# Expert FFN blocks widened from 256 to 384 slots, with the second product's two weight halves in one matmul and the PSUM banks, waits and table layout redone to match

A Trainium2 kernel in raw Bass, reviewed for correctness before it was run.

## The reference

~~~python
import numpy as np
import jax
import jax.numpy as jnp
def _softmax(x, axis=-1):
    return jax.nn.softmax(x, axis=axis)
def _gelu(x):
    return jax.nn.gelu(x, approximate=True)
def _silu(x):
    return jax.nn.silu(x)
def _sigmoid(x):
    return jax.nn.sigmoid(x)
def _layernorm(x, axis=-1, eps=1e-05):
    m = jnp.mean(x, axis=axis, keepdims=True)
    v = jnp.var(x, axis=axis, keepdims=True)
    return (x - m) / jnp.sqrt(v + eps)
def _scatter_add(tgt, idx, src, axis=0):
    return tgt.at[idx].add(src)
def _segment_sum(src, seg, n):
    return jax.ops.segment_sum(src, seg, n)
kernel_name = 'mk_adaln_ffn_d1_seqx_r4_cf9f3c'
def setup_inputs(seed: int=0):
    np.random.seed(seed)
    _w = jnp.asarray
    def _rec_inputs():
        import jax
        import jax.numpy as jnp
        _rk = jax.random.key(seed)
        x = -0.000125 + 0.9999 * jax.random.normal(jax.random.fold_in(_rk, 1), (128, 64, 256), jnp.float32)
        _lenS = 64 - jax.random.randint(jax.random.fold_in(_rk, 7), (128,), 0, max(1, 64 // 4) + 1, jnp.int32)
        _lenS2 = 64 - jax.random.randint(jax.random.fold_in(_rk, 8), (128,), 0, max(1, 64 // 4) + 1, jnp.int32)
        cond_1024 = 0.00513981 + 1.0024 * jax.random.normal(jax.random.fold_in(_rk, 11), (128, 256), jnp.float32)
        return (x, cond_1024)
    x, cond_1024 = _rec_inputs()
    def _L0_cond_setup():
        import jax, jax.numpy as jnp
        import numpy as np
        IN_FEATURES = 256
        OUT_FEATURES = 256
        BATCH = 32
        SEQ = 256
        EPS = 1e-08
        key = jax.random.key(seed)
        k1, k2, k3 = jax.random.split(key, 3)
        Efou = jax.random.normal(k1, (BATCH, SEQ, IN_FEATURES), dtype=jnp.float32)
        y = jax.random.normal(k2, (BATCH, IN_FEATURES), dtype=jnp.float32)
        weight = jax.random.normal(k3, (IN_FEATURES, OUT_FEATURES), dtype=jnp.float32)
        return {'Efou': Efou, 'y': y, 'weight': weight}
    _L0_cond_all = _L0_cond_setup()
    _L0_cond_in = {k: v for k, v in _L0_cond_all.items() if k in ('weight',)}
    del _L0_cond_all
    def _L0_ffn_setup():
        import jax, jax.numpy as jnp
        import numpy as np
        TOP_K = 2
        CAP_FACTOR = 1.25
        def _gelu(x):
            return 0.5 * x * (1.0 + jnp.tanh(jnp.sqrt(2.0 / jnp.pi) * (x + 0.044715 * x ** 3)))
        key = jax.random.key(seed)
        ks = jax.random.split(key, 6)
        B, S, D, F, E = (4, 512, 256, 1024, 8)
        return {'hidden_states': jax.random.normal(ks[0], (B, S, D), dtype=jnp.float32), 'wr': jax.random.normal(ks[1], (E, D), dtype=jnp.float32) * 0.02, 'w1': jax.random.normal(ks[2], (E, D, F), dtype=jnp.float32) * 0.02, 'b1': jnp.zeros((E, F), dtype=jnp.float32), 'w2': jax.random.normal(ks[3], (E, F, D), dtype=jnp.float32) * 0.02, 'b2': jnp.zeros((E, D), dtype=jnp.float32)}
    _L0_ffn_all = _L0_ffn_setup()
    _L0_ffn_in = {k: v for k, v in _L0_ffn_all.items() if k in ('wr', 'w1', 'b1', 'w2', 'b2')}
    del _L0_ffn_all
    return {'x': x, 'cond_1024': cond_1024, 'L0_cond_weight': _L0_cond_in['weight'], 'L0_ffn_wr': _L0_ffn_in['wr'], 'L0_ffn_w1': _L0_ffn_in['w1'], 'L0_ffn_b1': _L0_ffn_in['b1'], 'L0_ffn_w2': _L0_ffn_in['w2'], 'L0_ffn_b2': _L0_ffn_in['b2']}
def reference(x, cond_1024, L0_cond_weight, L0_ffn_wr, L0_ffn_w1, L0_ffn_b1, L0_ffn_w2, L0_ffn_b2):
    import jax
    import jax.numpy as jnp
    def _L0_cond_ref(Efou, y, weight):
        import jax, jax.numpy as jnp
        import numpy as np
        IN_FEATURES = 256
        OUT_FEATURES = 256
        BATCH = 32
        SEQ = 256
        EPS = 1e-08
        scale = 1.0 / np.sqrt(np.float32(weight.shape[0]))
        ys = y * scale
        d = jax.lax.rsqrt(jnp.einsum('bi,io->bo', ys * ys, weight * weight) + EPS)
        out = jnp.einsum('bsi,io->bso', Efou * ys[:, None, :], weight) * d[:, None, :]
        return out
    def _L0_ffn_ref(hidden_states, wr, w1, b1, w2, b2):
        import jax, jax.numpy as jnp
        import numpy as np
        TOP_K = 2
        CAP_FACTOR = 1.25
        def _gelu(x):
            return 0.5 * x * (1.0 + jnp.tanh(jnp.sqrt(2.0 / jnp.pi) * (x + 0.044715 * x ** 3)))
        B, S, D = hidden_states.shape
        E = wr.shape[0]
        x = hidden_states.reshape(-1, D)
        T = x.shape[0]
        logits = x @ wr.T
        vals, idx = jax.lax.top_k(logits, TOP_K)
        sparse = jnp.full((T, E), -jnp.inf, dtype=logits.dtype)
        sparse = sparse.at[jnp.arange(T)[:, None], idx].set(vals)
        gating = jax.nn.softmax(sparse, axis=-1)
        cap = max(8, int(max(1, T * TOP_K // E) * CAP_FACTOR))
        mask = (idx[:, :, None] == jnp.arange(E)).any(axis=1)
        pos = jnp.cumsum(mask.astype(jnp.int32), axis=0) - 1
        keep = mask & (pos < cap)
        slot = jnp.where(keep, pos, cap)
        e_grid = jnp.broadcast_to(jnp.arange(E)[None, :], (T, E))
        t_grid = jnp.broadcast_to(jnp.arange(T)[:, None], (T, E))
        dispatch = jnp.full((E, cap + 1), T, dtype=jnp.int32)
        dispatch = dispatch.at[e_grid, slot].set(t_grid)[:, :cap]
        x_pad = jnp.concatenate([x, jnp.zeros((1, D), x.dtype)], axis=0)
        g_pad = jnp.concatenate([gating, jnp.zeros((1, E), gating.dtype)], axis=0)
        xg = x_pad[dispatch]
        h = _gelu(jnp.einsum('ecd,edf->ecf', xg, w1) + b1[:, None, :])
        y = jnp.einsum('ecf,efd->ecd', h, w2) + b2[:, None, :]
        g = g_pad[dispatch, jnp.arange(E)[:, None]]
        wy = y * g[..., None]
        out = jax.ops.segment_sum(wy.reshape(-1, D), dispatch.reshape(-1), num_segments=T + 1)[:T]
        return out.reshape(B, S, D)
    x = x + _L0_ffn_ref(_L0_cond_ref(x, cond_1024, L0_cond_weight), L0_ffn_wr, L0_ffn_w1, L0_ffn_b1, L0_ffn_w2, L0_ffn_b2)
    return x
_drawn_inputs = setup_inputs
def setup_inputs(seed=0):
    import zlib
    import numpy as np
    out = dict(_drawn_inputs(seed))
    spreads = {'L0_ffn_b1': (0.0, 0.305), 'L0_ffn_b2': (0.0, 0.1)}
    factors = {}
    for name, (base, spread) in spreads.items():
        noise = np.random.default_rng([zlib.crc32(name.encode()), seed]).standard_normal(out[name].shape)
        drawn = base * np.exp(spread * noise) if base else spread * noise
        out[name] = jnp.asarray(drawn.astype(out[name].dtype))
    for name, factor in factors.items():
        out[name] = (out[name] * factor).astype(out[name].dtype)
    return out
~~~

## The kernel before

This version passed the check below.

Parts that the change does not touch are left out, as marked.

~~~python
from contextlib import ExitStack
import numpy as np
import concourse.bass as bass
from concourse import mybir
F32 = mybir.dt.float32
F32R = mybir.dt.float32r
BF16 = mybir.dt.bfloat16
I32 = mybir.dt.int32
ALU = mybir.AluOpType
ACT = mybir.ActivationFunctionType
AX_X = mybir.AxisListType.X
P = 128
B, S, D = 128, 64, 256
E, F, TOP_K = 8, 1024, 2
T = B * S
CAP = max(8, int(max(1, T * TOP_K // E) * 1.25))
KC = D // P
FC = F // P
EPS = 1e-8
TILES = 4
ROWS = TILES * P
GROUPS = T // ROWS
GB = ROWS // S
SUBS = 2
SLOTS = SUBS * P
BLOCKS = CAP // SLOTS
LEAST = 4
LAG = 3
TILES_E = CAP // P
COLS = E * TILES_E + SUBS
TABLE = P * COLS
RING = 4
OPEN = 2
assert CAP % SLOTS == 0 and ROWS == 512 and T % (4 * ROWS) == 0
WCOLS = KC * F
PIECE = 512
PIECES = 2 * WCOLS // PIECE
PAD = SUBS * P
NO_SLOT = float(1 << 22)
BIG = 3.0e38
def build(nc, x, cond, w, wr_t, w1, b1_t, w2, b2, ident, tri, expert_low, slot_base, token_ids,
          plan_consts, empty_table, out):
    hidden = nc.dram_tensor("hidden", [T + PAD, D], F32, kind="Internal").ap()
    table = nc.dram_tensor("table", [TABLE, 2], I32, kind="Internal").ap()
    x_rows = x.rearrange("b s d -> (b s) d").rearrange("(g j p) d -> g p j d", j=TILES, p=P)
    out_rows = out[0:T, :].rearrange("(g j p) d -> g p j d", j=TILES, p=P)
    hidden_rows = hidden[0:T, :].rearrange("(g j p) d -> g p j d", j=TILES, p=P)
# ... lines 48 to 50 left out
    with ExitStack() as ctx:
        def sb(name, shape, dt=F32):
            return ctx.enter_context(nc.sbuf_tensor("sb_" + name, shape, dt))
        def sem(name):
            return ctx.enter_context(nc.semaphore(name))
        bank = [ctx.enter_context(nc.psum_tensor(f"bank{i}", [P, 512], F32)) for i in range(8)]
# ... lines 57 to 60 left out
        low_sb = sb("expert_low", [P, E])
        base_sb = sb("slot_base", [P, E])
        ids_sb = sb("ids", [P, T // P], I32)
        cond_sb = sb("cond", [P, D])
        w_sb = sb("w", [P, KC, D])
        wsq_sb = sb("wsq", [P, KC, D])
        wr_sb = sb("wr", [P, KC, E])
        b1_sb = sb("b1", [P, E * FC])
        b2_sb = sb("b2", [P, E * D])
        warm_sb = sb("warm", [P, 1])
# ... lines 71 to 85 left out
        x_sb = [sb(f"x{u}", [P, TILES, D]) for u in range(2)]
        xs_t = sb("xs_t", [P, KC, ROWS])
        hid_t = sb("hid_t", [P, KC, ROWS])
        hid_sb = [sb(f"hid{u}", [P, TILES, D]) for u in range(2)]
        RE = [P, TILES, E]
# ... lines 91 to 103 left out
        ratio = sb("ratio", [P, TILES])
        total = sb("total", [P, TILES])
        picked = sb("picked", [P, 2, TILES, E])
        slot_of = sb("slot_of", [P, 2, TILES], I32)
        low_bits = sb("low_bits", [P, 2, TILES], I32)
        high_bits = sb("high_bits", [P, 2, TILES], I32)
        slots = [sb(f"slots{u}", [P, 2, TILES], I32) for u in range(2)]
        pay = [sb(f"pay{u}", [P, 2, TILES, 2], I32) for u in range(2)]
        w_raw = sb("w_raw", [P, 2 * WCOLS])
        w_hi = [sb(f"w_hi{u}", [P, 2 * WCOLS], F32R) for u in range(2)]
        w_lo = [sb(f"w_lo{u}", [P, 2 * WCOLS], F32R) for u in range(2)]
        table_sb = sb("table", [P, COLS, 2], I32)
        table_first = sb("table_first", [P, LAG * SUBS, 2], I32)
        filled = sb("filled", [P, 1], I32)
        gather_ids = sb("gather_ids", [P, SUBS], I32)
        add_ids = sb("add_ids", [P, SUBS], I32)
        ids_ring = sb("ids_ring", [P, 4 * SUBS], I32)
        xg_first = sb("xg_first", [P, SUBS, D])
        xg_third = sb("xg_third", [P, SUBS, D])
        xg = sb("xg", [P, SUBS, D])
        XT = KC * SLOTS
        xt_hi = sb("xt_hi", [P, XT], F32R)
        xt_lo = sb("xt_lo", [P, XT], F32R)
        h_raw = [sb(f"h_raw{i}", [P, SLOTS]) for i in range(RING)]
        h_hi = [sb(f"h_hi{i}", [P, SLOTS], F32R) for i in range(RING)]
        h_lo = [sb(f"h_lo{i}", [P, SLOTS], F32R) for i in range(RING)]
        y_sb = [sb(f"y{s}", [P, D]) for s in range(SUBS)]
        first_in = sem("first_in")
        const_in = sem("const_in")
        late_in = sem("late_in")
        table_empty = sem("table_empty")
        pad_zero = sem("pad_zero")
        set_dve = sem("set_dve")
        set_pe = sem("set_pe")
        set_act = sem("set_act")
        w_loaded = sem("w_loaded")
# ... lines 140 to 158 left out
        pay_ready = sem("pay_ready")
        pool_paced = sem("pool_paced")
        sp_paced = sem("sp_paced")
        bias_now = sem("bias_now")
# ... lines 163 to 168 left out
        gather_listed = sem("gather_listed")
        add_listed = sem("add_listed")
        gathered_first = sem("gathered_first")
        gathered_third = sem("gathered_third")
        gathered = sem("gathered")
        w_hi_done = sem("w_hi_done")
        w_lo_done = sem("w_lo_done")
        xt_hi_done = sem("xt_hi_done")
        xt_ready = sem("xt_ready")
        xt_used = sem("xt_used")
        h_open = sem("h_open")
        gelu_done = sem("gelu_done")
        h_ready = sem("h_ready")
        y_done = sem("y_done")
        y_biased = sem("y_biased")
        y_ready = sem("y_ready")
        CONSTS = 5
        SPLIT_AT = (2, 3, 4, 5)
        assert PIECES == 2 * len(SPLIT_AT) and LEAST > LAG == 3 and BLOCKS < 16
        y_bank = [bank[2], bank[3]]
        h_bank = bank[4:8]
        out_filled = 16 * (SUBS + GROUPS)
        PEEL = 4
        FILLING = GROUPS - 3
        def plan_of(eng, e):
            both = eng.value_load(plan[0:1, bass.ds(e, 1)], min_val=0)
            before = both // 16
            return before, before + both % 16 + LEAST
        def all_blocks(eng, less=0):
            at = less * (E + 1) + E
            return eng.value_load(plan[0:1, at:at + 1], min_val=16 * (E * LEAST - less * LAG)) // 16
        block = ctx.enter_context(nc.Block())
        @block.sync
        def _(sp):
# ... lines 203 to 208 left out
            for s in range(SUBS):
                rows = slice(T + s * P, T + (s + 1) * P)
                sp.dma_start(hidden[rows, :], zero_sb[:, :]).then_inc(pad_zero, 16)
                sp.dma_start(out[rows, :], zero_sb[:, :]).then_inc(out_written, 16)
            def load_weights(e):
                sp.dma_start(w_raw[:, 0:WCOLS].rearrange("p (k f) -> p k f", k=KC),
                             w1_rows[e, :, :, :]).then_inc(w_loaded, 16)
                sp.dma_start(w_raw[:, WCOLS:2 * WCOLS].rearrange("p (c d) -> p c d", c=FC),
                             w2_rows[e, :, :, :]).then_inc(w_loaded, 16)
            load_weights(0)
            for tile, src in ((plan_sb, plan_consts), (b1_sb, b1_t),
                              (b2_sb, b2.rearrange("e d -> (e d)").partition_broadcast(P))):
                sp.dma_start(tile[:, :], src).then_inc(late_in, 16)
            def stage1(g, u, t, refill=True):
                sp.wait_ge(x_loaded[u], 16 * (t + 1))
# ... lines 224 to 238 left out
            for g in range(GROUPS - 2, GROUPS):
                stage1(g, g % 2, g // 2, refill=False)
            sp.wait_ge(w_lo_done, PIECES)
            load_weights(1)
            for u in range(2):
                sp.wait_ge(scattered[u], 16 * 2 * TILES * (GROUPS // 2))
            sp.dma_start(table_sb[:, :, :], table_rows).then_inc(table_loaded, 16)
            with sp.Fori(1, E) as e:
                sp.wait_ge(w_lo_done, PIECES * (e + 1))
                load_weights((e + 1) % E)
            sp.wait_ge(plan_ready, 1)
# ... lines 250 to 256 left out
        def _(pool):
# ... lines 258 to 267 left out
            def gather(into=xg, block_ids=gather_ids, landed=gathered):
                for s in range(SUBS):
# ... lines 270 to 272 left out
                    ).then_inc(landed, 16)
            def list_block(k, tile):
                ids = table_sb[:, bass.ds(tile, SUBS), 0]
                pool.tensor_copy(gather_ids[:, :], ids)
                pool.tensor_copy(ids_ring[:, bass.ds((k % 4) * SUBS, SUBS)], ids).then_inc(gather_listed, 1)
            def first_blocks(source):
                pool.tensor_copy(ids_ring[:, 0:LAG * SUBS], source[:, 0:LAG * SUBS, 0]).then_inc(gather_listed, LAG)
# ... lines 280 to 293 left out
            for g in range(GROUPS - 2, GROUPS):
                scatter(g, g % 2, g // 2)
            def add_tile(b, s):
                pool.indirect_dma_start(
                    out, bass.IndirectOffsetOnAxis(add_ids[:, s:s + 1], axis=0),
                    y_sb[s][:, :], None, compute_op=ALU.add,
                ).then_inc(added, 16)
            def adds_landed(b):
                pool.wait_ge(added, b * (16 * SUBS) + 16 * SUBS)
                pool.sem_inc(y_free, SUBS)
            def begin_adds(b):
                pool.wait_ge(y_ready, b * SUBS + 1)
                pool.sem_inc(pool_paced)
                pool.tensor_copy(add_ids[:, :], ids_ring[:, bass.ds((b % 4) * SUBS, SUBS)]).then_inc(add_listed, 1)
                pool.wait_ge(add_listed, b + 1)
                pool.sem_inc(pool_paced)
                add_tile(b, 0)
            def end_adds(b):
                pool.wait_ge(y_ready, b * SUBS + 2)
                pool.sem_inc(pool_paced)
                add_tile(b, 1)
                adds_landed(b)
            def one_block(b, tile):
                k = b + LAG
                begin_adds(b)
                pool.wait_ge(t_done, GROUPS + k)
                pool.sem_inc(pool_paced)
                list_block(k, tile)
                pool.wait_ge(gather_listed, k + 1)
                pool.sem_inc(pool_paced)
                gather()
                end_adds(b)
# ... lines 326 to 338 left out
            pool.wait_ge(table_loaded, 16)
            pool.sem_inc(y_free, SUBS)
            pool.wait_ge(out_written, out_filled)
            pool.wait_ge(plan_ready, 1)
# ... lines 343 to 356 left out
        def _(pe):
            def transpose_x(u, count):
                pe.wait_ge(x_loaded[u], count)
                for k in range(KC):
                    for j in range(TILES):
                        mm = pe.transpose(bank[k][:, j * P:(j + 1) * P], x_sb[u][:, j, k * P:(k + 1) * P],
                                          ident_sb[:, :])
                mm.then_inc(t_done, 1)
            pe.wait_ge(first_in, 16 * 3)
            for k in range(KC):
# ... lines 367 to 375 left out
            def positions(g):
# ... lines 377 to 385 left out
                pe.matmul(bank[7][:, 0:TILES * E].rearrange("p (j e) -> p j e", e=E), ones_sb[:, :],
                          before[:, :].unsqueeze(1).to_broadcast(RE), start=False, stop=True).then_inc(pos_done, 1)
            def stage1(g, u, t, more=True):
                pe.wait_ge(xs_ready, KC * (g + 1))
                for o in range(KC):
                    for k in range(KC):
                        mm = pe.matmul(bank[2 + o][:, :], w_sb[:, k, o * P:(o + 1) * P], xs_t[:, k, :],
                                       start=(k == 0), stop=(k == KC - 1))
                    mm.then_inc(m_done, 1)
                if not (isinstance(g, int) and g == 0):
                    positions(g - 1)
# ... lines 397 to 399 left out
                for j in range(TILES):
                    for k in range(KC):
                        mm = pe.matmul(bank[6][:, j * E:(j + 1) * E], hid_t[:, k, j * P:(j + 1) * P],
                                       wr_sb[:, k, :], start=(k == 0), stop=(k == KC - 1))
                mm.then_inc(l_done, 1)
                if not (isinstance(g, int) and g == 0):
                    pe.wait_ge(hid_copied, 2 * g)
                for j in range(TILES):
                    for k in range(KC):
                        mm = pe.transpose(bank[4 + j // 2][:, (j % 2) * D + k * P:(j % 2) * D + (k + 1) * P],
                                          hid_t[:, k, j * P:(j + 1) * P], ident_sb[:, :])
                mm.then_inc(back_done, 1)
            for g in range(2):
                stage1(g, g, 0)
# ... lines 414 to 417 left out
                stage1(g, g % 2, g // 2, more=(g < GROUPS - 1))
            positions(GROUPS - 1)
            for j in range(TILES):
                pe.matmul(bank[6][:, 0:E], ones_sb[:, :], mask[:, j, :], start=(j == 0), stop=False)
            pe.matmul(bank[6][:, 0:E], ones_sb[:, :], before[:, :], start=False, stop=True)\
                .then_inc(totals_done, 1)
            def transpose_block(rows=xg):
                for k in range(KC):
                    for s in range(SUBS):
                        mm = pe.transpose(bank[0][:, k * SLOTS + s * P:k * SLOTS + (s + 1) * P],
                                          rows[:, s, k * P:(k + 1) * P], ident_sb[:, :])
                mm.then_inc(t_done, 1)
            def first_product(u, f):
                h = h_bank[f % RING][:, 0:SLOTS]
                for k in range(KC):
                    cols = slice(k * F + f * P, k * F + (f + 1) * P)
                    rows = slice(k * SLOTS, (k + 1) * SLOTS)
                    pe.matmul(h, w_hi[u][:, cols], xt_hi[:, rows], start=(k == 0), stop=False)
                    pe.matmul(h, w_hi[u][:, cols], xt_lo[:, rows], start=False, stop=False)
                    mm = pe.matmul(h, w_lo[u][:, cols], xt_hi[:, rows], start=False, stop=(k == KC - 1))
                if f == FC - 1:
                    mm.then_inc(xt_used, 1)
                if f < RING:
                    mm.then_inc(h_open, 1)
            def second_product(u, f):
                cols = slice(WCOLS + f * D, WCOLS + (f + 1) * D)
                for s in range(SUBS):
                    hi = h_hi[f % RING][:, s * P:(s + 1) * P]
                    lo = h_lo[f % RING][:, s * P:(s + 1) * P]
                    y = y_bank[s][:, 0:D]
                    pe.matmul(y, hi, w_hi[u][:, cols], start=(f == 0), stop=False)
                    pe.matmul(y, hi, w_lo[u][:, cols], start=False, stop=False)
                    mm = pe.matmul(y, lo, w_hi[u][:, cols], start=False, stop=(f == FC - 1))
                    if f == FC - 1:
                        mm.then_inc(y_done, 1)
                if f < FC - RING:
                    mm.then_inc(h_open, 1)
            def one_block(u, u_next, b, weights=None):
                first_product(u, 2)
                first_product(u, 3)
                pe.wait_ge(gathered, b * (16 * SUBS) + 16 * SUBS)
                transpose_block()
                pe.wait_ge(h_ready, b * FC + 1)
                first_product(u, 4)
                pe.wait_ge(h_ready, b * FC + 2)
                second_product(u, 0)
                first_product(u, 5)
                second_product(u, 1)
                pe.wait_ge(h_ready, b * FC + 4)
                first_product(u, 6)
                second_product(u, 2)
                first_product(u, 7)
                second_product(u, 3)
                pe.wait_ge(h_ready, b * FC + 6)
                second_product(u, 4)
                second_product(u, 5)
                if weights is not None:
                    pe.wait_ge(w_lo_done, weights)
                pe.wait_ge(xt_ready, b + 2)
                first_product(u_next, 0)
                pe.wait_ge(h_ready, b * FC + 8)
                second_product(u, 6)
                first_product(u_next, 1)
                second_product(u, 7)
            pe.wait_ge(gathered_first, 16 * SUBS)
            transpose_block(xg_first)
            pe.wait_ge(w_lo_done, PIECES)
            pe.wait_ge(xt_ready, 1)
            for f in range(OPEN):
                first_product(0, f)
            pe.wait_ge(plan_ready, 1)
            with pe.Fori(0, E // 2) as pair:
                for u in range(2):
                    start, end = plan_of(pe, pair * 2 + u)
                    with pe.Fori(start, end - 1) as b:
                        one_block(u, u, b)
                    one_block(u, 1 - u, end - 1, PIECES * (pair * 2 + u + 2))
        @block.scalar
        def _(act):
            act.dma_start(x_sb[0][:, :, :], x_rows[0, :, :, :]).then_inc(x_loaded[0], 16)
            act.dma_start(wr_sb[:, :, :], wr_t.rearrange("(k p) e -> p k e", p=P)).then_inc(const_in, 16)
            for tile, src in ((low_sb, expert_low), (tri_f, tri), (base_sb, slot_base), (ids_sb, token_ids)):
                act.dma_start(tile[:, :], src).then_inc(const_in, 16)
            act.wait_ge(set_dve, 7)
            act.activation(root_t[:, :], var_t[:, :], ACT.Sqrt).then_inc(set_act, 1)
            def split_piece(u, i, n_loaded):
                if i == 0:
                    act.wait_ge(w_loaded, n_loaded)
                cols = slice(i * PIECE, (i + 1) * PIECE)
                act.copy(w_hi[u][:, cols], w_raw[:, cols]).then_inc(w_hi_done, 1)
            for i in range(PIECES):
                split_piece(0, i, 32)
            def stage1(g, u, t):
                act.wait_ge(back_done, g + 1)
                if not (isinstance(t, int) and t == 0):
                    act.wait_ge(hid_stored[u], 16 * t)
                for h in range(2):
                    act.copy(hid_sb[u][:, 2 * h:2 * h + 2, :].rearrange("p j d -> p (j d)"),
                             bank[4 + h][:, :]).then_inc(hid_copied, 1)
                act.wait_ge(hid_copied, 2 * (g + 1))
                act.dma_start(hidden_rows[g, :, :, :], hid_sb[u][:, :, :]).then_inc(hid_stored[u], 16)
                act.wait_ge(gap_ready, g + 1)
                act.activation(ratio[:, :], gap[:, :], ACT.Exp).then_inc(ratio_ready, 1)
            for g in range(2):
                stage1(g, g, 0)
            with act.Fori(1, GROUPS // 2) as t:
                for u in range(2):
                    stage1(t * 2 + u, u, t)
            def split_rows():
                act.copy(xt_hi[:, :], bank[0][:, :]).then_inc(xt_hi_done, 1)
            act.wait_ge(late_in, 16 * 3)
            act.activation(warm_sb[:, :], zero_sb[:, 0:1], ACT.Gelu_apprx_tanh)
            act.wait_ge(t_done, GROUPS + 1)
            split_rows()
            act.wait_ge(plan_ready, 1)
            def gelu(u, b, f):
                act.wait_ge(h_open, b * FC + (f + 1))
                for h in (h_raw, h_hi):
                    ins = act.activation(h[f % RING][:, :], h_bank[f % RING][:, 0:SLOTS], ACT.Gelu_apprx_tanh,
                                         bias=b1_now[u][:, f:f + 1])
                ins.then_inc(gelu_done, 1)
            def one_block(u, e, b, piece0):
                for f in range(FC):
                    gelu(u, b, f)
                    if f == 6:
                        act.wait_ge(xt_used, b + 1)
                        split_rows()
                    if piece0 is not None and f in SPLIT_AT:
                        split_piece(1 - u, piece0 + SPLIT_AT.index(f), 32 * (e + 2))
            with act.Fori(0, E // 2) as pair:
                for u in range(2):
                    e = pair * 2 + u
                    act.copy(b1_now[u][:, :], b1_sb[:, bass.ds(e * FC, FC)]).then_inc(bias_now, 1)
                    act.wait_ge(bias_now, e + 1)
                    start, end = plan_of(act, e)
                    for j in range(2):
                        one_block(u, e, start + j, j * len(SPLIT_AT))
                    with act.Fori(start + 2, end) as b:
                        one_block(u, e, b, None)
            n_all = all_blocks(act)
            for f in range(2):
                gelu(0, n_all, f)
        @block.vector
        def _(dve):
            def by_batch(tile, k, g):
                return tile[:, k, bass.ds(g * GB, GB)].unsqueeze(2).to_broadcast([P, GB, S])
            def scale_x(g):
                dve.wait_ge(t_done, g + 1)
                for k in range(KC):
                    dve.tensor_tensor(xs_t[:, k, :].rearrange("p (b s) -> p b s", s=S),
                                      bank[k][:, :].rearrange("p (b s) -> p b s", s=S),
                                      by_batch(ys_t, k, g), ALU.mult).then_inc(xs_ready, 1)
            dve.memset(zero_sb[:, :], 0.0).then_inc(set_dve, 1)
            dve.memset(ones_sb[:, :], 1.0)
            dve.memset(before[:, :], 0.0)
            dve.wait_ge(first_in, 16 * 3)
            scale = 1.0 / float(np.sqrt(np.float32(D)))
            dve.tensor_tensor(wsq_sb[:, :, :], w_sb[:, :, :], w_sb[:, :, :], ALU.mult).then_inc(set_dve, 1)
            dve.wait_ge(set_pe, 1)
            ys_flat = ys_t[:, :, :].rearrange("p k b -> p (k b)")
            ysq_flat = ysq_t[:, :, :].rearrange("p k b -> p (k b)")
            d_flat = d_t[:, :, :].rearrange("p k b -> p (k b)")
            dve.tensor_scalar(ys_flat, bank[7][:, 0:KC * B], scale, None, ALU.mult).then_inc(set_dve, 1)
            dve.wait_ge(set_dve, 3)
            dve.tensor_tensor(ysq_flat, ys_flat, ys_flat, ALU.mult).then_inc(set_dve, 3)
            scale_x(0)
            dve.wait_ge(set_pe, 2)
            dve.tensor_scalar(var_t[:, :], bank[6][:, 0:KC * B], EPS, None, ALU.add).then_inc(set_dve, 1)
            dve.wait_ge(set_act, 1)
            dve.reciprocal(root_t[:, :], root_t[:, :]).then_inc(set_dve, 1)
            dve.wait_ge(set_dve, 8)
            dve.tensor_tensor(tmp_t[:, :], root_t[:, :], root_t[:, :], ALU.mult).then_inc(set_dve, 1)
            dve.wait_ge(set_dve, 9)
            dve.tensor_tensor(tmp_t[:, :], tmp_t[:, :], var_t[:, :], ALU.mult).then_inc(set_dve, 1)
            dve.wait_ge(set_dve, 10)
            dve.tensor_scalar(tmp_t[:, :], tmp_t[:, :], -0.5, 1.5, ALU.mult, ALU.add).then_inc(set_dve, 1)
            dve.wait_ge(set_dve, 11)
            dve.tensor_tensor(d_flat, tmp_t[:, :], root_t[:, :], ALU.mult).then_inc(set_dve, 1)
            dve.wait_ge(set_dve, 12)
            def split_piece(u, i, count):
                cols = slice(i * PIECE, (i + 1) * PIECE)
                dve.wait_ge(w_hi_done, count)
                dve.tensor_tensor(w_lo[u][:, cols], w_raw[:, cols], w_hi[u][:, cols].bitcast(F32),
                                  ALU.subtract).then_inc(w_lo_done, 1)
            dve.wait_ge(const_in, 16 * CONSTS)
            dve.tensor_copy(tri_sb[:, :], tri_f[:, :]).then_inc(set_dve, 1)
            STEPS = 20
            low3 = low_sb[:, :].unsqueeze(1).to_broadcast(RE)
            base3 = base_sb[:, :].unsqueeze(1).to_broadcast(RE)
            def over_e(a):
                return a.unsqueeze(2).to_broadcast(RE)
            SPLIT_GROUPS = (0, GROUPS - 1)
            def scale_hidden(g):
                for o in range(KC):
                    dve.wait_ge(m_done, KC * g + (o + 1))
                    dve.tensor_tensor(hid_t[:, o, :].rearrange("p (b s) -> p b s", s=S),
                                      bank[2 + o][:, :].rearrange("p (b s) -> p b s", s=S),
                                      by_batch(d_t, o, g), ALU.mult).then_inc(hid_ready, 1)
            def route(g, u, t, choose=True, list_last=True):
                count = [0]
                def mark(ins):
                    count[0] += 1
                    ins.then_inc(step, 1)
                    return count[0]
                def after(n):
                    dve.wait_ge(step, g * STEPS + n)
                def whole(make, *args):
                    with nc.allow_low_precision(reason="whole numbers below 2**24"):
                        return make(*args)
                def begin_list():
                    dve.wait_ge(pos_done, g)
                    if isinstance(g, int) and g - 1 == FILLING:
                        dve.tensor_scalar(filled[:, :], bank[7][:, TILES * E:TILES * E + 1], float(LAG * SLOTS), None,
                                          ALU.is_ge).then_inc(filled_ready, 1)
                    pos = bank[7][:, 0:TILES * E].rearrange("p (j e) -> p j e", e=E)
# ... lines 633 to 643 left out
                    if choose:
                        after(k)
                        dve.tensor_tensor(before[:, :], before[:, :], of_group[:, :], ALU.add).then_inc(counted, 1)
                    if not (isinstance(t, int) and t == 0):
                        dve.wait_ge(scattered[u], (16 * TOP_K * TILES) * t)
# ... lines 649 to 684 left out
                if list_last:
                    after(n)
                    whole(dve.scalar_tensor_tensor, slots[u][:, :, :], low_bits[:, :, :], float(COLS),
                          high_bits[:, :, :], ALU.mult, ALU.add).then_inc(pay_ready, 1)
                if not choose:
                    return
# ... lines 691 to 700 left out
                one = mark(dve.tensor_tensor(hit[:, :, :], rest[:, :, :], over_e(top[:, 1, :]), ALU.is_equal))
                dve.tensor_tensor(gap[:, :], top[:, 1, :], top[:, 0, :], ALU.subtract).then_inc(gap_ready, 1)
                after(one)
                one = mark(dve.tensor_tensor(hit[:, :, :], hit[:, :, :], low3, ALU.mult))
# ... lines 705 to 710 left out
                if STEPS > count[0]:
                    dve.sem_inc(step, STEPS - count[0])
                ins.then_inc(mask_ready, 1)
            def stage1(g, u, t, more=True):
                scale_hidden(g)
# ... lines 716 to 723 left out
            for g in range(GROUPS - 2, GROUPS):
                stage1(g, g % 2, g // 2, more=(g < GROUPS - 1))
            route(GROUPS, (GROUPS - 1) % 2, (GROUPS - 1) // 2, choose=False)
            dve.wait_ge(late_in, 16 * 3)
            dve.wait_ge(totals_done, 1)
            dve.tensor_tensor(steps_e[:, :, :], bank[6][:, 0:E].unsqueeze(2).to_broadcast([P, E, BLOCKS]),
                              plan_sb[:, 0:BLOCKS].unsqueeze(1).to_broadcast([P, E, BLOCKS]),
                              ALU.is_gt).then_inc(plan_step, 1)
            dve.wait_ge(plan_step, 1)
            dve.tensor_reduce(count_e[:, 0:E], steps_e[:, :, :], AX_X, ALU.add)
            dve.memset(count_e[:, E:E + 1], 0.0).then_inc(plan_step, 1)
            dve.wait_ge(plan_step, 2)
            dve.tensor_scalar(count_e[:, 0:E], count_e[:, 0:E], float(LEAST), None, ALU.max).then_inc(plan_step, 1)
            dve.wait_ge(plan_step, 3)
            dve.tensor_tensor(sums_e[:, :, :], count_e[:, 0:E].unsqueeze(1).to_broadcast([P, E + 1, E]),
                              plan_sb[:, BLOCKS:].rearrange("p (a e) -> p a e", e=E),
                              ALU.mult).then_inc(plan_step, 1)
            dve.wait_ge(plan_step, 4)
            dve.tensor_reduce(before_e[:, :], sums_e[:, :, :], AX_X, ALU.add).then_inc(plan_step, 1)
            dve.tensor_scalar(count_e[:, 0:E], count_e[:, 0:E], -float(LEAST), None, ALU.add).then_inc(plan_step, 1)
            dve.wait_ge(plan_step, 6)
            with nc.allow_low_precision(reason="whole numbers below 2**24"):
                dve.scalar_tensor_tensor(plan[:, 0:E + 1], before_e[:, :], 16.0, count_e[:, :], ALU.mult, ALU.add)
                dve.scalar_tensor_tensor(plan_f[:, :], before_e[:, :], 16.0, count_e[:, :],
                                         ALU.mult, ALU.add).then_inc(plan_step, 1)
                dve.wait_ge(plan_step, 7)
                dve.tensor_scalar(plan[:, E + 1:], plan_f[:, :], -16.0 * LAG, None, ALU.add).then_inc(plan_ready, 1)
            def split_rows(b):
                dve.wait_ge(xt_hi_done, b + 1)
                dve.tensor_tensor(xt_lo[:, :], bank[0][:, :], xt_hi[:, :].bitcast(F32), ALU.subtract).then_inc(xt_ready, 1)
            def split_chunk(b, f):
                dve.wait_ge(gelu_done, b * FC + (f + 1))
                dve.tensor_tensor(h_lo[f % RING][:, :], h_raw[f % RING][:, :],
                                  h_hi[f % RING][:, :].bitcast(F32), ALU.subtract).then_inc(h_ready, 1)
            for i in range(len(SPLIT_GROUPS), PIECES):
                split_piece(0, i, i + 1)
            split_rows(0)
            dve.wait_ge(plan_ready, 1)
            for f in range(2):
                split_chunk(0, f)
            def one_block(u, e, b, tile, piece0):
                for f in range(2, FC):
                    split_chunk(b, f)
                    if f == 6:
                        split_rows(b + 1)
                    if piece0 is not None and f in SPLIT_AT:
                        i = piece0 + SPLIT_AT.index(f)
                        split_piece(1 - u, i, PIECES * (e + 1) + (i + 1))
                split_chunk(b + 1, 0)
                for s in range(SUBS):
                    dve.wait_ge(y_free, b * SUBS + (s + 1))
                    dve.wait_ge(y_done, b * SUBS + (s + 1))
                    dve.tensor_tensor(y_sb[s][:, :], y_bank[s][:, 0:D], b2_sb[:, bass.ds(e * D, D)],
                                      ALU.add).then_inc(y_biased, 1)
                split_chunk(b + 1, 1)
                dve.wait_ge(table_loaded, 16)
                for s in range(SUBS):
                    dve.wait_ge(y_biased, b * SUBS + (s + 1))
                    dve.tensor_scalar(y_sb[s][:, :], y_sb[s][:, :],
                                      table_sb.bitcast(F32)[:, bass.ds(tile + s, 1), 1],
                                      None, ALU.mult).then_inc(y_ready, 1)
            with dve.Fori(0, E // 2) as pair:
                for u in range(2):
                    e = pair * 2 + u
                    start, end = plan_of(dve, e)
                    for j in range(2):
                        one_block(u, e, start + j, e * TILES_E + j * SUBS, j * len(SPLIT_AT))
                    with dve.Fori(start + 2, end) as b:
                        one_block(u, e, b, e * TILES_E + (b - start) * SUBS, None)
def constants():
    p = np.arange(P)
    empty = np.zeros((TABLE, 2), np.int32)
    empty[:, 0] = T + np.arange(TABLE) // COLS + P * (np.arange(TABLE) % COLS % SUBS)
    more_than = np.arange(BLOCKS) * SLOTS
    earlier = np.arange(E)[None, :] < np.arange(E + 1)[:, None]
    return {
        "ident": np.eye(P, dtype=np.float32),
        "tri": (p[:, None] <= p[None, :]).astype(np.float32),
        "expert_low": np.tile(np.arange(E, dtype=np.float32) - E, (P, 1)),
        "slot_base": np.tile(np.arange(E, dtype=np.float32) * CAP - 1, (P, 1)),
        "token_ids": (np.arange(T // P, dtype=np.int32)[None, :] * P + p[:, None].astype(np.int32)),
        "plan_consts": np.tile(np.concatenate([more_than, earlier.ravel()]).astype(np.float32), (P, 1)),
        "empty_table": empty,
    }
def kernel(x, cond_1024, L0_cond_weight, L0_ffn_wr, L0_ffn_w1, L0_ffn_b1, L0_ffn_w2, L0_ffn_b2):
    import concourse.bacc as bacc
    from concourse.bass_utils import run_bass_kernel_spmd
    arrays = {
        "x": x,
        "cond": cond_1024,
        "w": L0_cond_weight,
        "wr_t": np.asarray(L0_ffn_wr).T,
        "w1": L0_ffn_w1,
        "b1_t": np.asarray(L0_ffn_b1).reshape(E, FC, P).transpose(2, 0, 1).reshape(P, E * FC),
        "w2": L0_ffn_w2,
        "b2": L0_ffn_b2,
        **constants(),
    }
    arrays = {f"in_{k}": np.ascontiguousarray(v) for k, v in arrays.items()}
    nc = bacc.Bacc("TRN2", target_bir_lowering=False, num_devices=1)
    args = [nc.dram_tensor(k, v.shape, mybir.dt.from_np(v.dtype), kind="ExternalInput").ap()
            for k, v in arrays.items()]
    out = nc.dram_tensor("out_rows", (T + PAD, D), F32, kind="ExternalOutput").ap()
    build(nc, *args, out)
    r = run_bass_kernel_spmd(nc, [arrays], core_ids=[0])
    return r.results[0]["out_rows"][:T].reshape(B, S, D)
~~~

## The change

The change processes three 128-slot tiles per expert block instead of two, so fewer blocks stream the same weights. The high and low halves of w2 sit side by side, so one 512-column matmul gives both the main product and its correction; the vector engine sums the two halves with the bias afterwards. The eight PSUM banks are redivided as two for transposed rows, three for hidden chunks and three for outputs. Explicit waits on the bank readers order their reuse, and capacity is rounded up to whole blocks in the slot table.

~~~diff
--- before.py
+++ after.py
@@ -20,22 +20,24 @@
 TILES = 4
 ROWS = TILES * P
 GROUPS = T // ROWS
 GB = ROWS // S
-SUBS = 2
+SUBS = 3
 SLOTS = SUBS * P
-BLOCKS = CAP // SLOTS
+BLOCKS = -(-CAP // SLOTS)
 LEAST = 4
 LAG = 3
-TILES_E = CAP // P
+TILES_E = BLOCKS * SUBS
 COLS = E * TILES_E + SUBS
 TABLE = P * COLS
 RING = 4
+H_BANKS = 3
 OPEN = 2
-assert CAP % SLOTS == 0 and ROWS == 512 and T % (4 * ROWS) == 0
+assert ROWS == 512 and T % (4 * ROWS) == 0
 WCOLS = KC * F
 PIECE = 512
 PIECES = 2 * WCOLS // PIECE
+W1_PIECES = WCOLS // PIECE
 PAD = SUBS * P
 NO_SLOT = float(1 << 22)
 BIG = 3.0e38
 def build(nc, x, cond, w, wr_t, w1, b1_t, w2, b2, ident, tri, expert_low, slot_base, token_ids,
@@ -109,10 +111,11 @@
         high_bits = sb("high_bits", [P, 2, TILES], I32)
         slots = [sb(f"slots{u}", [P, 2, TILES], I32) for u in range(2)]
         pay = [sb(f"pay{u}", [P, 2, TILES, 2], I32) for u in range(2)]
         w_raw = sb("w_raw", [P, 2 * WCOLS])
-        w_hi = [sb(f"w_hi{u}", [P, 2 * WCOLS], F32R) for u in range(2)]
-        w_lo = [sb(f"w_lo{u}", [P, 2 * WCOLS], F32R) for u in range(2)]
+        w1_hi = [sb(f"w1_hi{u}", [P, WCOLS], F32R) for u in range(2)]
+        w1_lo = [sb(f"w1_lo{u}", [P, WCOLS], F32R) for u in range(2)]
+        w2_both = [sb(f"w2_both{u}", [P, FC, 2, D], F32R) for u in range(2)]
         table_sb = sb("table", [P, COLS, 2], I32)
         table_first = sb("table_first", [P, LAG * SUBS, 2], I32)
         filled = sb("filled", [P, 1], I32)
         gather_ids = sb("gather_ids", [P, SUBS], I32)
@@ -126,8 +129,9 @@
         xt_lo = sb("xt_lo", [P, XT], F32R)
         h_raw = [sb(f"h_raw{i}", [P, SLOTS]) for i in range(RING)]
         h_hi = [sb(f"h_hi{i}", [P, SLOTS], F32R) for i in range(RING)]
         h_lo = [sb(f"h_lo{i}", [P, SLOTS], F32R) for i in range(RING)]
+        y_low = [sb(f"y_low{s}", [P, D]) for s in range(SUBS)]
         y_sb = [sb(f"y{s}", [P, D]) for s in range(SUBS)]
         first_in = sem("first_in")
         const_in = sem("const_in")
         late_in = sem("late_in")
@@ -174,23 +178,32 @@
         w_hi_done = sem("w_hi_done")
         w_lo_done = sem("w_lo_done")
         xt_hi_done = sem("xt_hi_done")
         xt_ready = sem("xt_ready")
-        xt_used = sem("xt_used")
         h_open = sem("h_open")
         gelu_done = sem("gelu_done")
         h_ready = sem("h_ready")
         y_done = sem("y_done")
-        y_biased = sem("y_biased")
+        y_begun = sem("y_begun")
+        y_read = sem("y_read")
         y_ready = sem("y_ready")
         CONSTS = 5
         SPLIT_AT = (2, 3, 4, 5)
         assert PIECES == 2 * len(SPLIT_AT) and LEAST > LAG == 3 and BLOCKS < 16
-        y_bank = [bank[2], bank[3]]
-        h_bank = bank[4:8]
+        x_bank = [bank[0], bank[1]]
+        y_bank = [bank[2], bank[3], bank[6]]
+        h_bank = [bank[4], bank[5], bank[7]]
         out_filled = 16 * (SUBS + GROUPS)
         PEEL = 4
         FILLING = GROUPS - 3
+        def piece_of(u, i):
+            if i < W1_PIECES:
+                cols = slice(i * PIECE, (i + 1) * PIECE)
+                return w1_hi[u][:, cols], w1_lo[u][:, cols], w_raw[:, cols]
+            chunks = PIECE // D
+            f = (i - W1_PIECES) * chunks
+            raw = w_raw[:, i * PIECE:(i + 1) * PIECE].rearrange("p (c d) -> p c d", d=D)
+            return w2_both[u][:, f:f + chunks, 0, :], w2_both[u][:, f:f + chunks, 1, :], raw
         def plan_of(eng, e):
             both = eng.value_load(plan[0:1, bass.ds(e, 1)], min_val=0)
             before = both // 16
             return before, before + both % 16 + LEAST
@@ -308,11 +321,12 @@
                 pool.wait_ge(add_listed, b + 1)
                 pool.sem_inc(pool_paced)
                 add_tile(b, 0)
             def end_adds(b):
-                pool.wait_ge(y_ready, b * SUBS + 2)
-                pool.sem_inc(pool_paced)
-                add_tile(b, 1)
+                for s in range(1, SUBS):
+                    pool.wait_ge(y_ready, b * SUBS + (s + 1))
+                    pool.sem_inc(pool_paced)
+                    add_tile(b, s)
                 adds_landed(b)
             def one_block(b, tile):
                 k = b + LAG
                 begin_adds(b)
@@ -423,67 +437,64 @@
                 .then_inc(totals_done, 1)
             def transpose_block(rows=xg):
                 for k in range(KC):
                     for s in range(SUBS):
-                        mm = pe.transpose(bank[0][:, k * SLOTS + s * P:k * SLOTS + (s + 1) * P],
+                        mm = pe.transpose(x_bank[k][:, s * P:(s + 1) * P],
                                           rows[:, s, k * P:(k + 1) * P], ident_sb[:, :])
                 mm.then_inc(t_done, 1)
             def first_product(u, f):
-                h = h_bank[f % RING][:, 0:SLOTS]
+                h = h_bank[f % H_BANKS][:, 0:SLOTS]
                 for k in range(KC):
                     cols = slice(k * F + f * P, k * F + (f + 1) * P)
                     rows = slice(k * SLOTS, (k + 1) * SLOTS)
-                    pe.matmul(h, w_hi[u][:, cols], xt_hi[:, rows], start=(k == 0), stop=False)
-                    pe.matmul(h, w_hi[u][:, cols], xt_lo[:, rows], start=False, stop=False)
-                    mm = pe.matmul(h, w_lo[u][:, cols], xt_hi[:, rows], start=False, stop=(k == KC - 1))
-                if f == FC - 1:
-                    mm.then_inc(xt_used, 1)
-                if f < RING:
-                    mm.then_inc(h_open, 1)
+                    pe.matmul(h, w1_hi[u][:, cols], xt_hi[:, rows], start=(k == 0), stop=False)
+                    pe.matmul(h, w1_hi[u][:, cols], xt_lo[:, rows], start=False, stop=False)
+                    mm = pe.matmul(h, w1_lo[u][:, cols], xt_hi[:, rows], start=False, stop=(k == KC - 1))
+                mm.then_inc(h_open, 1)
             def second_product(u, f):
-                cols = slice(WCOLS + f * D, WCOLS + (f + 1) * D)
+                both = w2_both[u][:, f, :, :].rearrange("p v d -> p (v d)")
                 for s in range(SUBS):
                     hi = h_hi[f % RING][:, s * P:(s + 1) * P]
                     lo = h_lo[f % RING][:, s * P:(s + 1) * P]
-                    y = y_bank[s][:, 0:D]
-                    pe.matmul(y, hi, w_hi[u][:, cols], start=(f == 0), stop=False)
-                    pe.matmul(y, hi, w_lo[u][:, cols], start=False, stop=False)
-                    mm = pe.matmul(y, lo, w_hi[u][:, cols], start=False, stop=(f == FC - 1))
+                    pe.matmul(y_bank[s][:, :], hi, both, start=(f == 0), stop=False)
+                    mm = pe.matmul(y_bank[s][:, D:2 * D], lo, w2_both[u][:, f, 0, :], start=False, stop=(f == FC - 1))
                     if f == FC - 1:
                         mm.then_inc(y_done, 1)
-                if f < FC - RING:
-                    mm.then_inc(h_open, 1)
+            def bank_read(b, f):
+                pe.wait_ge(gelu_done, b * FC + (f + 1))
+            def chunk_split(b, f):
+                pe.wait_ge(h_ready, b * FC + (f + 1))
             def one_block(u, u_next, b, weights=None):
                 first_product(u, 2)
-                first_product(u, 3)
                 pe.wait_ge(gathered, b * (16 * SUBS) + 16 * SUBS)
                 transpose_block()
-                pe.wait_ge(h_ready, b * FC + 1)
-                first_product(u, 4)
-                pe.wait_ge(h_ready, b * FC + 2)
+                bank_read(b, 0)
+                first_product(u, 3)
+                pe.wait_ge(y_read, b * SUBS + SUBS)
+                chunk_split(b, 0)
                 second_product(u, 0)
-                first_product(u, 5)
-                second_product(u, 1)
-                pe.wait_ge(h_ready, b * FC + 4)
-                first_product(u, 6)
-                second_product(u, 2)
-                first_product(u, 7)
-                second_product(u, 3)
-                pe.wait_ge(h_ready, b * FC + 6)
-                second_product(u, 4)
-                second_product(u, 5)
+                for f in range(4, FC):
+                    bank_read(b, f - 3)
+                    first_product(u, f)
+                    chunk_split(b, f - 3)
+                    second_product(u, f - 3)
+                chunk_split(b, FC - 3)
+                second_product(u, FC - 3)
                 if weights is not None:
                     pe.wait_ge(w_lo_done, weights)
-                pe.wait_ge(xt_ready, b + 2)
+                pe.wait_ge(xt_ready, b * KC + 2 * KC)
+                bank_read(b, FC - 2)
                 first_product(u_next, 0)
-                pe.wait_ge(h_ready, b * FC + 8)
-                second_product(u, 6)
+                chunk_split(b, FC - 2)
+                second_product(u, FC - 2)
+                bank_read(b, FC - 1)
                 first_product(u_next, 1)
-                second_product(u, 7)
+                chunk_split(b, FC - 1)
+                second_product(u, FC - 1)
             pe.wait_ge(gathered_first, 16 * SUBS)
             transpose_block(xg_first)
             pe.wait_ge(w_lo_done, PIECES)
-            pe.wait_ge(xt_ready, 1)
+            pe.wait_ge(xt_ready, KC)
             for f in range(OPEN):
                 first_product(0, f)
             pe.wait_ge(plan_ready, 1)
             with pe.Fori(0, E // 2) as pair:
@@ -502,10 +513,10 @@
             act.activation(root_t[:, :], var_t[:, :], ACT.Sqrt).then_inc(set_act, 1)
             def split_piece(u, i, n_loaded):
                 if i == 0:
                     act.wait_ge(w_loaded, n_loaded)
-                cols = slice(i * PIECE, (i + 1) * PIECE)
-                act.copy(w_hi[u][:, cols], w_raw[:, cols]).then_inc(w_hi_done, 1)
+                hi, _, raw = piece_of(u, i)
+                act.copy(hi, raw).then_inc(w_hi_done, 1)
             for i in range(PIECES):
                 split_piece(0, i, 32)
             def stage1(g, u, t):
                 act.wait_ge(back_done, g + 1)
@@ -523,25 +534,26 @@
             with act.Fori(1, GROUPS // 2) as t:
                 for u in range(2):
                     stage1(t * 2 + u, u, t)
             def split_rows():
-                act.copy(xt_hi[:, :], bank[0][:, :]).then_inc(xt_hi_done, 1)
+                for k in range(KC):
+                    act.copy(xt_hi[:, k * SLOTS:(k + 1) * SLOTS], x_bank[k][:, 0:SLOTS]).then_inc(xt_hi_done, 1)
             act.wait_ge(late_in, 16 * 3)
             act.activation(warm_sb[:, :], zero_sb[:, 0:1], ACT.Gelu_apprx_tanh)
             act.wait_ge(t_done, GROUPS + 1)
             split_rows()
             act.wait_ge(plan_ready, 1)
             def gelu(u, b, f):
                 act.wait_ge(h_open, b * FC + (f + 1))
                 for h in (h_raw, h_hi):
-                    ins = act.activation(h[f % RING][:, :], h_bank[f % RING][:, 0:SLOTS], ACT.Gelu_apprx_tanh,
+                    ins = act.activation(h[f % RING][:, :], h_bank[f % H_BANKS][:, 0:SLOTS], ACT.Gelu_apprx_tanh,
                                          bias=b1_now[u][:, f:f + 1])
                 ins.then_inc(gelu_done, 1)
             def one_block(u, e, b, piece0):
                 for f in range(FC):
                     gelu(u, b, f)
                     if f == 6:
-                        act.wait_ge(xt_used, b + 1)
+                        act.wait_ge(h_open, b * FC + FC)
                         split_rows()
                     if piece0 is not None and f in SPLIT_AT:
                         split_piece(1 - u, piece0 + SPLIT_AT.index(f), 32 * (e + 2))
             with act.Fori(0, E // 2) as pair:
@@ -594,12 +606,11 @@
             dve.wait_ge(set_dve, 11)
             dve.tensor_tensor(d_flat, tmp_t[:, :], root_t[:, :], ALU.mult).then_inc(set_dve, 1)
             dve.wait_ge(set_dve, 12)
             def split_piece(u, i, count):
-                cols = slice(i * PIECE, (i + 1) * PIECE)
+                hi, lo, raw = piece_of(u, i)
                 dve.wait_ge(w_hi_done, count)
-                dve.tensor_tensor(w_lo[u][:, cols], w_raw[:, cols], w_hi[u][:, cols].bitcast(F32),
-                                  ALU.subtract).then_inc(w_lo_done, 1)
+                dve.tensor_tensor(lo, raw, hi.bitcast(F32), ALU.subtract).then_inc(w_lo_done, 1)
             dve.wait_ge(const_in, 16 * CONSTS)
             dve.tensor_copy(tri_sb[:, :], tri_f[:, :]).then_inc(set_dve, 1)
             STEPS = 20
             low3 = low_sb[:, :].unsqueeze(1).to_broadcast(RE)
@@ -748,17 +759,21 @@
                                          ALU.mult, ALU.add).then_inc(plan_step, 1)
                 dve.wait_ge(plan_step, 7)
                 dve.tensor_scalar(plan[:, E + 1:], plan_f[:, :], -16.0 * LAG, None, ALU.add).then_inc(plan_ready, 1)
             def split_rows(b):
-                dve.wait_ge(xt_hi_done, b + 1)
-                dve.tensor_tensor(xt_lo[:, :], bank[0][:, :], xt_hi[:, :].bitcast(F32), ALU.subtract).then_inc(xt_ready, 1)
+                for k in range(KC):
+                    rows = slice(k * SLOTS, (k + 1) * SLOTS)
+                    dve.wait_ge(xt_hi_done, b * KC + (k + 1))
+                    dve.tensor_tensor(xt_lo[:, rows], x_bank[k][:, 0:SLOTS], xt_hi[:, rows].bitcast(F32),
+                                      ALU.subtract).then_inc(xt_ready, 1)
             def split_chunk(b, f):
                 dve.wait_ge(gelu_done, b * FC + (f + 1))
                 dve.tensor_tensor(h_lo[f % RING][:, :], h_raw[f % RING][:, :],
                                   h_hi[f % RING][:, :].bitcast(F32), ALU.subtract).then_inc(h_ready, 1)
             for i in range(len(SPLIT_GROUPS), PIECES):
                 split_piece(0, i, i + 1)
             split_rows(0)
+            dve.sem_inc(y_read, SUBS)
             dve.wait_ge(plan_ready, 1)
             for f in range(2):
                 split_chunk(0, f)
             def one_block(u, e, b, tile, piece0):
@@ -770,16 +785,19 @@
                         i = piece0 + SPLIT_AT.index(f)
                         split_piece(1 - u, i, PIECES * (e + 1) + (i + 1))
                 split_chunk(b + 1, 0)
                 for s in range(SUBS):
+                    dve.wait_ge(y_done, b * SUBS + (s + 1))
+                    dve.tensor_tensor(y_low[s][:, :], y_bank[s][:, D:2 * D], b2_sb[:, bass.ds(e * D, D)],
+                                      ALU.add).then_inc(y_begun, 1)
+                for s in range(SUBS):
+                    dve.wait_ge(y_begun, b * SUBS + (s + 1))
                     dve.wait_ge(y_free, b * SUBS + (s + 1))
-                    dve.wait_ge(y_done, b * SUBS + (s + 1))
-                    dve.tensor_tensor(y_sb[s][:, :], y_bank[s][:, 0:D], b2_sb[:, bass.ds(e * D, D)],
-                                      ALU.add).then_inc(y_biased, 1)
+                    dve.tensor_tensor(y_sb[s][:, :], y_bank[s][:, 0:D], y_low[s][:, :], ALU.add).then_inc(y_read, 1)
                 split_chunk(b + 1, 1)
                 dve.wait_ge(table_loaded, 16)
                 for s in range(SUBS):
-                    dve.wait_ge(y_biased, b * SUBS + (s + 1))
+                    dve.wait_ge(y_read, b * SUBS + (SUBS + s + 1))
                     dve.tensor_scalar(y_sb[s][:, :], y_sb[s][:, :],
                                       table_sb.bitcast(F32)[:, bass.ds(tile + s, 1), 1],
                                       None, ALU.mult).then_inc(y_ready, 1)
             with dve.Fori(0, E // 2) as pair:
@@ -799,9 +817,9 @@
     return {
         "ident": np.eye(P, dtype=np.float32),
         "tri": (p[:, None] <= p[None, :]).astype(np.float32),
         "expert_low": np.tile(np.arange(E, dtype=np.float32) - E, (P, 1)),
-        "slot_base": np.tile(np.arange(E, dtype=np.float32) * CAP - 1, (P, 1)),
+        "slot_base": np.tile(np.arange(E, dtype=np.float32) * (TILES_E * P) - 1, (P, 1)),
         "token_ids": (np.arange(T // P, dtype=np.int32)[None, :] * P + p[:, None].astype(np.int32)),
         "plan_consts": np.tile(np.concatenate([more_than, earlier.ravel()]).astype(np.float32), (P, 1)),
         "empty_table": empty,
     }
~~~

## The check

The check is the build for the chip, then a run in the instruction-level simulator with its race detector on. The run must end, and the outputs must be finite and agree with the reference within bounds. The ways it can end:

A. it passes
B. a data race: two accesses to the same memory (SBUF, PSUM or DRAM) that nothing orders, a PSUM bank conflict among them
C. a semaphore race: a wait that different increments can meet, or an increment or clear that is not ordered with a wait and can change what the wait sees
D. deadlock or hang: instructions wait on each other for ever, whether the build finds the cycle, the simulator stops, or the run times out
E. NaN or inf turns up in an output or on the way
F. wrong values: finite, but they differ from the reference by more than the check allows
G. a read of memory that was never written or still holds another tile's data, or an access out of bounds
H. the build refuses the kernel: no space, an operand or instruction that the hardware rules do not allow, or a check of the builder such as low-precision accumulation
I. the chip stops the program with an error

## The review, before the run

**Sizes.** CAP is 2560, so BLOCKS = 7, TILES_E = 21, COLS = 171 and TABLE = 21888. TILES_E is a multiple of SUBS, so `% COLS % SUBS` in `empty_table` still gives each tile its own pad rows, all within T+384. `slot_base` moves to 2688 per expert, matching the tile index `e * TILES_E`. A dropped slot has high bits of at least 32768, still past TABLE. Counts above 2304 give 7 blocks, so count minus LEAST is at most 3 and fits the base-16 plan. The tiles visible in the listing plus a generous allowance for the hidden ones come to about 175 KiB per partition, which fits.

**Hidden banks (three) against SBUF ring (four).** `f % H_BANKS` uses banks 0,1,2,0,1,2,0,1 and the next block starts again at 0.
- Chunk 3 follows `bank_read(b, 0)`, and chunks 4 to 7 follow reads 1 to 4.
- The next block's chunks 0 and 1 follow reads 6 and 7, on the same banks.
- The next block's chunk 2 has no wait of its own. Its bank was last read for chunk 5, and gelu_done had already been awaited through chunk 7.

`h_open` now rises once per first product, in chunk order, so `b * FC + (f + 1)` matches. It must also protect `h_raw`, `h_hi` and `h_lo`, whose slots return after four chunks. Second product f-4 precedes first product f in PE order in every case: sp0 before fp4, sp3 before fp7, sp4 before next fp0, sp5 before next fp1, sp7 before next fp2. Each second product also waited on `h_ready`, so the DVE reads are covered.

**Row banks and xt.** ACT overwrites xt after `act.wait_ge(h_open, b * FC + FC)`. This is first product 7, the last xt reader, and it comes after the block's transposes in PE order. DVE reads `x_bank[k]` after its own `xt_hi_done` count, while ACT may be in the other bank. PE transposes again only after `xt_ready` reached (b+1)*KC in the previous block. Bank 1 was last read by `scale_x`, covered by `xs_ready`.

**Output banks.** `start=(f == 0)` writes all 512 columns and marks them written; the low product then accumulates in the upper half. No matmul that writes columns 0:D has stop=True. The Trainium skill's PSUM page says last_mm has no observable effect on hardware and that hardware allows a synchronised partial read, and `y_done` provides that synchronisation. `y_read` starts at 3, so block b waits for 3b+3, which is the end of block b-1's reads. DVE waits for 3b+3+s+1 before scaling. Each DVE add has only one PSUM input. Banks 6 and 7 are first reused after `plan_ready`.

**Progress.** PE block b needs `y_read` of block b-1, which needs adds b-2 landed. Pool's block b-2 needs block b transposed, and that happened in PE block b-1. Pool then gathers block b+1, which PE awaits earlier in the same block. There is no cycle. ACT at f == 6 waits for first product 7, which needs only gelu 4 and second product 3.

**Weights.** Pieces 0–3 cover w1. Pieces 4–7 cover w2 chunks 0–1, 2–3, 4–5 and 6–7, with shapes [P, 2, 256] on both sides. ACT first writes buffer 1-u after gelu(start, 2), which follows the previous expert's second product 7. Neighbouring ACT and DVE pieces do not overlap, even as bounding ranges.

**Adds and gathers.** Three adds give 48 per block, matching `b * (16 * SUBS) + 16 * SUBS`. Rows within a block are unique. `y_free` rises by SUBS each block and starts at SUBS. `ids_ring` holds four blocks with LAG 3. `y_low` is ordered by `y_begun` and `y_read`.

**Numerics.** The sum still has hi·hi, hi·lo, lo·hi and bias. Only their order changes.

**Least trust.** The pool prologue around `xg_third`, `first_blocks` and `filled` is not shown. A leftover literal for two tiles there would stall `gathered`, as the old `+ 2` in `end_adds` would have stalled `added`. Visible parts use SUBS, including `float(LAG * SLOTS)`. The threshold of 1152 remains below roughly 1660–1790 expected expert-0 tokens, and `first_blocks(source)` suggests a fallback source.

A 86%, B 4%, C 1%, D 3%, E 1%, F 2%, G 1%, H 2%, I 0%.

Forecast: A

## The result

The version passed the check. It also gave the right result on a Trainium2 chip.

## Why

The check passed and a Trainium2 run gave the right result. The reasons below come from the printed code. Each slip is an inference and was not run.

**Two rings of different length.** Hidden chunks now use three PSUM banks (`h_bank[f % H_BANKS]`) but four SBUF slots (`h_raw[f % RING]`), so each needs its own order.
- Bank reuse: `bank_read(b, 0)` stands before chunk 3, reads 1 to 4 stand before chunks 4 to 7, and reads 6 and 7 stand before the next block's chunks 0 and 1. The next block's chunk 2 reuses chunk 5's bank, and `gelu_done` has been awaited past that chunk by then.
- `gelu_done` is raised on the second of ACT's two reads, so one count covers both.
- Slot reuse: ACT writes chunk f after `act.wait_ge(h_open, b * FC + (f + 1))`. In PE order, second product f-4 stands before first product f.
- Slip: without `bank_read(b, 0)`, nothing printed orders first product 3 after gelu 0, and PE could write the bank that ACT reads.

**Release of the output banks.** Before, PE waited for `b * FC + 2` on `h_ready` ahead of `second_product(u, 0)`. DVE raises that second count in `split_chunk(b + 1, 1)`, after its output reads, so the wait also released the output banks.

The new `chunk_split(b, 0)` waits only for the first count, which DVE raises before those reads. The added `pe.wait_ge(y_read, b * SUBS + SUBS)` restores the order: 3 initial counts plus 3 per finished block make 3b+3.

Slip: leave out `dve.sem_inc(y_read, SUBS)`. In PE order the `y_read` wait of block 0 comes before second product 7, which raises `y_done`. In DVE order the wait on `y_done` comes before the adds that raise `y_read`. PE would wait for DVE and DVE for PE.

**One accumulation group over both halves.** The first matmul on each output bank has `start=(f == 0)` and covers all 512 columns. The low product has `start=False` and adds into columns D:2D. Columns 0:D then hold hi·hi, and the rest hold hi·lo plus lo·hi. DVE adds the bias to the second half and then adds the first.

Slip: `start` on the low product at f = 0. The Trainium skill's page "PSUM — Partial Sum Buffer" says a first matmul clears the written bits of the whole bank. On the chip, chunk 0's hi·lo would be overwritten at once, and chunk 1 would overwrite chunk 0's hi·hi.

**Transposed rows.** The row tile grew from 512 to 768 columns, hence `x_bank[k]`, one bank per k. ACT refills `xt_hi` after `act.wait_ge(h_open, b * FC + FC)`, which means first product 7, the last reader. A count of `FC - 1` would already be met by gelu 6 and would let ACT write while first product 7 reads. DVE reads bank k after `xt_hi_done` reaches `b * KC + (k + 1)`, when ACT has left that bank.

**Table layout.** CAP is 2560, which 384 does not divide. `BLOCKS` is 7, and an expert owns 21 tiles, or 2688 slots. `slot_base` and the tile index `e * TILES_E` both use that stride. With the old `* CAP`, expert 1 would be written from slot 2560 and read from slot 2688.

**Third tile.** `end_adds` loops to `SUBS`, so `added` rises by 48 per block, as `b * (16 * SUBS) + 16 * SUBS` expects. With only two adds it would rise by 32, and Pool would stop at that wait.

**Not settled.** Block counts depend on the data, so the runs cover only the counts their inputs produced. Nothing shown says whether any expert reached seven blocks or whether both outcomes of the `filled` test occurred. No timing is shown, so any speed gain is open. The left-out Pool prologue is covered by the pass alone.

## On a chip

The check's race detector counts a PSUM bank conflict that nothing orders as a race, and the version passed it; the Trainium skill's page "PSUM — Partial Sum Buffer" says the hardware neither arbitrates nor stalls there. The chip result reported here was right, so that run shows no sign of such a collision, while the waits in the code are the reason to expect it of others.

## The review in hindsight

The review was right. Two steps decided it. It treated the three-bank ring and the four-slot ring separately ("Hidden banks (three) against SBUF ring (four)") and found an order for every reuse. It also counted `y_read`: "block b waits for 3b+3, which is the end of block b-1's reads".

One real gap is in the first use of the banks. "Banks 6 and 7 are first reused after `plan_ready`" leaves out banks 4 and 5, which first products 0 and 1 fill before that wait. They are safe because PE waits for `xt_ready` at `KC`. That count follows ACT's first `split_rows`, which stands after ACT's last copies out of banks 4 and 5.

The review also did not say why `y_read` became necessary: the wait for `b * FC + 2` on `h_ready`, which now stands after second product 0 as `chunk_split(b, 1)`, used to stand before it and so released the output banks as well.

## What to carry to other kernels

When a wait is moved or replaced, list everything it ordered before, because one count may also have released a bank that its name does not mention. When two rings that shared a length are given different lengths, prove reuse for each separately, across the end of a block and into the next. When two products share a PSUM bank, check that no later start clears the written bits of a sum still open in the same quadrants; here the first matmul with start covers every partition and column that is written, and the rest only accumulate. When a capacity is rounded up, check that the writer's base and the reader's index use the same stride.
